# A change to a kernel

A Trainium2 kernel in raw Bass. Each change is traced through the code before it is run; then its result is given, and at the end why.

## The inputs

From the reference program:

~~~python
kernel_name = 'mk_gnn_resnorm_d4_gnn_r8_47b7a5'
~~~

The reference program's inputs, by name, type and shape:

~~~text
x: float32 [12500, 64]
src: int32 [412500]
dst: int32 [412500]
edge_attr_32: float32 [412500, 32]
edge_type_64: int32 [412500]
edge_weight1: float32 [412500, 1]
L0_gnn_basis: float32 [64, 64, 64]
L0_gnn_comp: float32 [64, 64]
L0_gnn_bias: float32 [64]
L0_gnn_res_w: float32 [64, 64]
L0_gnn_res_b: float32 [64]
L0_gnn_gamma: float32 [64]
L0_gnn_beta: float32 [64]
L1_gnn_W1: float32 [64, 128]
L1_gnn_b1: float32 [128]
L1_gnn_W2: float32 [128, 64]
L1_gnn_b2: float32 [64]
L2_gnn_mW1: float32 [160, 128]
L2_gnn_mb1: float32 [128]
L2_gnn_mW2: float32 [128, 64]
L2_gnn_mb2: float32 [64]
L2_gnn_uW1: float32 [128, 128]
L2_gnn_ub1: float32 [128]
L2_gnn_uW2: float32 [128, 64]
L2_gnn_ub2: float32 [64]
~~~

## The kernel

This version passes the check below. Parts that the changes do not touch are left out, as marked.

~~~python
import numpy as np
import concourse.bass as bass
from concourse import mybir
from contextlib import ExitStack
F32 = mybir.dt.float32
I32 = mybir.dt.int32
BF16 = mybir.dt.bfloat16
ALU = mybir.AluOpType
ACT = mybir.ActivationFunctionType
AX = mybir.AxisListType
N = 12500
E = 412500
P = 128
NT = 98
NP = NT * P
LAST = N - (NT - 1) * P
K = 24
KB = 26
EB = K * P
NB = 135
NR = 64
NQ = K // 4
ACCW = NP + P
NPAD = NB * EB - E
KL = -(-E // P) - (NB - 1) * K
# ... lines 26 to 49 stand in the diff
        def sb(name, shape, dt=F32):
            return ctx.enter_context(nc.sbuf_tensor(name, shape, dt))
        def dram(name, shape, dt=F32):
            return nc.dram_tensor(name, shape, dt).ap()
        Yd = dram("Yd", (NP, NR * 64))
        Td = dram("Td", (NP, 64))
        Ud = dram("Ud", (NP, 64))
# ... lines 57 to 63 stand in the diff
        basei = sb("basei", [P, NB + 1], I32)
        basea = sb("basea", [P, NA + 1], I32)
        basef = sb("basef", [P, NA + 1])
        X = sb("X", [P, NT * 64])
        Z = sb("Z", [P, NT * 65])
        deg = sb("deg", [P, NT])
        flagi = sb("flagi", [1, 1], I32)
        pcol = sb("pcol", [P, 1])
        halfi = sb("halfi", [1, 2 * NB + 4], I32)
        slot = sb("slot", [P, NA])
# ... lines 74 to 76 left out
        acc = sb("acc", [P, ACCW])
        vb = sb("vb", [P, 10 * 128])
        wA = sb("wA", [P, 256])
        wB = sb("wB", [P, 512])
        wC = sb("wC", [P, 512])
        big = sb("big", [P, 4 * KB * P])
        G = [big[:, j * KB * P:(j + 1) * KB * P] for j in range(2)]
        OH = [big[:, (j + 2) * KB * P:(j + 3) * KB * P] for j in range(2)]
        mt = [sb(f"mt{j}", [P, MA], I32) for j in range(2)]
        ix = [sb(f"ix{j}", [P, KA], I32) for j in range(2)]
        rel = [sb(f"rel{j}", [P, K]) for j in range(2)]
        PT_ = ctx.enter_context(nc.psum_tensor("ps", [P, 4096], F32))
        PS = [PT_[:, 512 * i:512 * (i + 1)] for i in range(8)]
# ... lines 90 to 93 left out
        def bc_f(v, t=NT, f=64):
            return v.unsqueeze(2).to_broadcast([P, t, f])
        def bc_t(v, t, f):
            return v.unsqueeze(1).to_broadcast([P, t, f])
        stored = ctx.enter_context(nc.semaphore("stored"))
        DENSE = {}
        def phase(names, body):
# ... lines 101 to 107 left out
            DENSE.update({n: ctx.enter_context(nc.semaphore(n)) for n in names if n not in DENSE})
            with ExitStack() as s:
                body(DENSE, s.enter_context(nc.Block()), s)
        used = []
        GENERAL = ["sa", "sb", "st", "sv", "su", "sn", "sz", "sl", "sq", "sr", "sx", "sw", "sk"]
        def edge_phase(names, body, *swdge):
# ... lines 114 to 126 stand in the diff
                turn(2 * i + 1, 1, i)
                turn(2 * i + 2, 0, i + 1)
            turn(count - 2, 1, count // 2 - 1)
            turn(count - 1, 0, count // 2)
        def at(b, n):
            return type(b) is int and b == n
        def reg(e, v):
            return v if type(v) is int else e.snap(v)
        def chain(eng, sem):
            n = [0]
            def link(ins):
                n[0] += 1
                ins.then_inc(sem, 1)
                eng.wait_ge(sem, n[0])
# ... lines 141 to 144 left out
        def ytab(sm, block, s):
            def loc(name, shape, dt=F32):
                return s.enter_context(nc.sbuf_tensor(name, shape, dt))
# ... lines 148 to 155 left out
            R3 = [R[q][:, :].rearrange("p (r o) -> p r o", o=64) for q in range(3)]
            da, di = acc[:, 0:NCA], acc[:, NCA:2 * NCA].bitcast(I32)
            lo_, hi_ = acc[:, NCA:2 * NCA], acc[:, 2 * NCA:3 * NCA]
            d0i, df = acc[:, 2 * NCA:3 * NCA + 1].bitcast(I32), Z[:, 0:NCA + 1]
# ... lines 160 to 167 stand in the diff
                return PS[c][:, :].rearrange("p (o r) -> p r o", r=64)
            def store(e, t):
                for h in range(2):
                    u = 2 * t + h
# ... lines 172 to 175 left out
            def _(e):
                def load(g):
                    t0, n = GRP[g]
                    if g >= 2:
                        e.wait_ge(sm["sp"], 7 * (g - 1))
                    for h in (LO, HI):
                        e.dma_start(xt[g % 2][h, 0:n * P], xT[:, t0 * P:(t0 + n) * P]).then_inc(sm[f"x{g % 2}"], 16)
                for q in range(4):
                    e.dma_start(big[0:64, 2048 * q:2048 * (q + 1)], basis[:, 2048 * q:2048 * (q + 1)]).then_inc(sm[f"wq{q}"], 16)
                load(0)
# ... lines 186 to 192 stand in the diff
                e.sem_inc(sm["go"], 1)
                e.dma_start(di, dstp).then_inc(sm["d"], 16)
                e.dma_start(d0i, d0.to_broadcast([P, NCA + 1])).then_inc(sm["d"], 16)
                for t in range(NT):
# ... lines 197 to 202 left out
            def _(e):
                link = chain(e, sm["sp"])
                flags = chain(e, sm["fl"])
                outside = (lambda: nc.gpsimd.tensor_copy(da, di),
# ... lines 207 to 211 left out
                           lambda: nc.gpsimd.tensor_tensor(da, da, da, ALU.mult),
                           lambda: nc.gpsimd.tensor_scalar(da, da, (W / 2) ** 2, None, ALU.is_gt),
                           lambda: nc.gpsimd.tensor_scalar(lo_, lo_, -0.5, None, ALU.is_lt),
# ... lines 215 to 220 stand in the diff
                    e.wait_ge(sm[f"x{g % 2}"], 32 * (g // 2 + 1))
                    if g >= 2:
                        e.wait_ge(sm["m"], 8 * (GRP[g - 2][0] + 4))
# ... lines 224 to 227 left out
                    link(nc.gpsimd.tensor_tensor(xr[HI, a], v[HI, a], xh[HI, a], ALU.subtract))
                    link(nc.gpsimd.tensor_copy(xA[g % 2][HI, a], xr[HI, a]))
                    link(nc.gpsimd.tensor_tensor(xr[HI, a], xr[HI, a], xA[g % 2][HI, a], ALU.subtract))
# ... lines 231 to 240 stand in the diff
                for o in range(64):
                    if o % 16 == 0:
                        e.wait_ge(sm[f"wq{o // 16}"], 16)
# ... lines 244 to 262 left out
            def evac(e, par, sem, copy, tiles):
                e.wait_ge(sm["ws"], 9)
                for t in tiles:
                    for c in range(par, 8, 2):
# ... lines 267 to 270 left out
                        copy(st[u % 4][:, (c % 4) * 512:(c % 4) * 512 + 512], PS[c][:, :]).then_inc(sm[sem], 1)
            @block.vector
            def _(e):
                nc.vector.memset(ones[:, :], 1.0)
                for c in range(9):
                    if c < 8:
                        e.wait_ge(sm["w0"], c + 1)
                        nc.vector.tensor_tensor(Wt[c], wps(c), R3[0][:, :, 8 * c:8 * c + 8],
                                                ALU.subtract).then_inc(sm["w1"], 1)
                    if c:
                        o = slice(8 * c - 8, 8 * c)
                        e.wait_ge(sm["w2"], c)
                        nc.vector.tensor_tensor(Wt[c - 1][LO], Wt[c - 1][LO], R3[1][LO, :, o],
                                                ALU.subtract).then_inc(sm["w3"], 1)
                nc.vector.tensor_copy(R[2][HI, :], R[0][HI, :]).then_inc(sm["ws"], 1)
                evac(e, 0, "cv", nc.vector.tensor_copy, range(8))
# ... lines 287 to 300 stand in the diff
                nc.vector.tensor_scalar(flagi[:, :], PS[0][0:1, 0:1], float(NPA), None, ALU.subtract)
            @block.scalar
            def _(e):
                e.dma_start(cT, compT).then_inc(sm["wc"], 16)
# ... lines 305 to 310 left out
                for c in range(10):
                    if c < 8:
                        e.wait_ge(sm["we"], c + 1)
                        nc.scalar.activation(R3[0][:, :, 8 * c:8 * c + 8], wps(c), ACT.Copy).then_inc(sm["w0"], 1)
                    if 1 <= c < 9:
                        e.wait_ge(sm["w1"], c)
                        nc.scalar.activation(R3[1][:, :, 8 * c - 8:8 * c], Wt[c - 1], ACT.Copy).then_inc(sm["w2"], 1)
                    if c >= 2:
                        e.wait_ge(sm["w3"], c - 1)
                        nc.scalar.activation(R3[2][LO, :, 8 * c - 16:8 * c - 8], Wt[c - 2][LO], ACT.Copy).then_inc(sm["ws"], 1)
                evac(e, 1, "ca", lambda d, sr: nc.scalar.activation(d, sr, ACT.Copy), range(NT))
                e.wait_ge(sm["v"], 16 * len(loads))
        phase(["wq0", "wq1", "wq2", "wq3", "wc", "we", "l", "go", "v", "sl", "w0", "w1", "w2", "w3", "ws", "x0", "x1", "sp", "d", "fl", "fc", "fm", "m", "cv", "ca", "y0", "y1", "y2", "y3"], ytab)
        def typed_pass(sm, block, s):
# ... lines 325 to 351 stand in the diff
            def sync(e):
# ... lines 353 to 375 stand in the diff
                        e.wait_ge(sm["pe"], reg(e, b))
# ... lines 377 to 398 stand in the diff
                    e.wait_ge(sm[f"m{j}"], loaded)
                    nc.vector.scalar_tensor_tensor(out=ix[j][:, :], in0=mt[j][:, 0:KA], scalar=float(NR),
                                                   in1=mt[j][:, KA:2 * KA], op0=ALU.mult, op1=ALU.add).then_inc(sm["ix"], 1)
# ... lines 402 to 406 left out
                    nc.vector.tensor_tensor(rl[j][:, :], mt[j][:, 2 * KA:3 * KA], mt[j][:, 3 * KA:3 * KA + 1].to_broadcast([P, KA]),
                                            ALU.subtract).then_inc(sm["pr"], 1)
                    e.wait_ge(sm["pr"], n)
                    nc.vector.scalar_tensor_tensor(out=two(vw[j][:, :]), in0=two(vw[j][:, :]), scalar=float(NT),
# ... lines 411 to 417 stand in the diff
                                            bc_f(vw[j][:, KA:2 * KA][:, k], m, NT), ALU.is_equal)
                    nc.vector.tensor_tensor(olo[r][:, 0:m, :], bc_t(iof[:, 0:P], m, P),
                                            bc_f(cl[j][:, KA:2 * KA][:, k], m, P), ALU.is_equal).then_inc(sm[f"gb{g}"], 1)
                def add(b, j):
                    at = e.value_load(basea[0:1, bass.ds(b, 1)], min_val=0, max_val=N)
                    dst = acc[0:65, bass.ds(at, P)]
# ... lines 424 to 526 stand in the diff
                            if c < PC_N:
                                nc.scalar.activation(wz[:, PC[c], 0:64], z3[:, PC[c], :], ACT.Copy).then_inc(sm["s1"], 1)
                            if c:
                                e.wait_ge(sm["s2"], c)
# ... lines 531 to 543 stand in the diff
                            if c >= 2:
                                e.wait_ge(sm["s5"], c - 1)
                            nc.vector.tensor_tensor(rest[c % 2], z3[:, PC[c], :], wz[:, PC[c], 0:64],
                                                    ALU.subtract).then_inc(sm["s2"], 1)
                        if c:
# ... lines 549 to 609 stand in the diff
        def choose(sm, block, fast, slow):
            engines = {"sync": block.sync, "gpsimd": block.gpsimd, "vector": block.vector,
                       "tensor": block.tensor, "scalar": block.scalar}
# ... lines 613 to 622 left out
        def general(sm, table, typed, wide, stores=0):
            F = P if wide else 65 if typed else 64
# ... lines 625 to 632 left out
            def chunks(e, f):
# ... lines 634 to 700 left out
            def vector(e):
                ready = chain(e, sm["sz"])
# ... lines 703 to 710 left out
                    def link(ins):
                        n[0] += 1
                        ins.then_inc(sm["sr"], 1)
                        e.wait_ge(sm["sr"], c * L + n[0])
# ... lines 715 to 744 left out
                def g(t):
                    e.wait_ge(sm["st"], t + (NB * K + 1))
                    dst = acc[0:F, bass.ds(t * P, P)]
# ... lines 748 to 750 left out
        PT = 14
        NPC = NT // PT
        PC = [slice(p * PT, (p + 1) * PT) for p in range(NPC)]
        def ln_vector(e, link, sm, src, d, sq, pre=None):
# ... lines 755 to 774 left out
        def dense0(sm, block, s):
            xt = OH[0][:, 0:1536].rearrange("p (a n) -> p a n", a=3)
            tr = OH[0][0:64, 1536:3072].rearrange("p (a n) -> p a n", a=3)
# ... lines 778 to 787 left out
            def at(p):
                return -(-PT * (p + 1) // 4) - 1
# ... lines 790 to 1100 left out
        def wide(sm, block, s):
# ... lines 1102 to 1117 left out
            def sync(e):
# ... lines 1119 to 1123 left out
                def load(b, j):
                    e.dma_start(dr[:, :], dstr[b].to_broadcast([HR, K * P])).then_inc(sm["dq"], 16)
                    e.dma_start(te[j][HR:P, :], efT[b].rearrange("f c n -> f (c n)")).then_inc(sm[f"f{j}"], 16)
                def turn(b, j, i):
                    if type(b) is not int or b + 2 < NB:
                        e.wait_ge(sm[f"g{j}"], 16 * K * i + 16 * K)
                        e.wait_ge(sm["rel"], reg(e, b + 1))
                        indices(b + 2, j)
                        e.wait_ge(sm["x2"], reg(e, b + 2))
                        load(b + 2, j)
# ... lines 1134 to 1143 left out
            def gpsimd(e):
                def turn(b, j, i):
                    if not at(b, 0):
                        e.wait_ge(sm["x2"], reg(e, b))
                    e.wait_ge(sm[f"m{j}"], 16 * i + 16)
                    e.sem_inc(sm["pool"], 1)
                    last, n = at(b, NB - 1), reg(e, b + 1)
                    for k in range(KL if last else K):
                        if k == 14:
                            e.wait_ge(sm["p0"], n)
                            e.sem_inc(sm["pool"], 1)
                        e.indirect_dma_start(gv[j][:, k, :], None, Pd,
                                             bass.IndirectOffsetOnAxis(ap=mt[j][:, k:k + 1], axis=0)
                                             ).then_inc(sm[f"g{j}"], 16)
                short_blocks(e, turn, NB)
            def vector(e):
                e.sem_inc(sm["x2"], 1)
                nc.vector.tensor_copy(ioP, io[:, :]).then_inc(sm["io"], 1)
# ... lines 1162 to 1191 left out
                def add(b, n):
                    at = e.value_load(basei[0:1, bass.ds(b, 1)], min_val=0, max_val=N)
                    e.wait_ge(sm["tr"], n)
                    dst = acc[:, bass.ds(at, P)]
                    nc.vector.tensor_tensor(dst, dst, turned, ALU.add).then_inc(sm["acc"], 1)
                def turn(b, j, i):
                    first, last, b = at(b, 0), at(b, NB - 1), reg(e, b)
                    n = reg(e, b + 1)
                    if not last:
                        prep(1 - j, 16 * (i + 1 + j), reg(e, b + 2), 16 * b + 32)
                    e.wait_ge(sm[f"g{j}"], 16 * K * i + 16 * (KL if last else K))
                    gather(0, j, n)
                    if last:
                        middle(0, n)
                        add_parts(b)
                        add(b - 1, b)
                        low(0, n)
                        return
                    gather(1, j, n)
                    middle(0, n)
                    gather(2, j, n)
                    if not first:
                        add_parts(b)
                    middle(1, n)
                    if not first:
                        add(b - 1, b)
                    low(0, n)
                    middle(2, n)
                    low(1, n)
                    low(2, n)
                    targets(1 - j)
# ... lines 1223 to 1228 left out
            def scalar(e):
                def load(b, j):
                    for h in range(2):
                        at = e.value_load(halfi[0:1, bass.ds(2 * b + h, 1)], min_val=0, max_val=N)
                        e.dma_start(qw[j][h][0:HR, :], Qd[bass.ds(at, HR), :]).then_inc(sm[f"f{j}"], 16)
# ... lines 1234 to 1239 left out
                def turn(b, j, i):
                    n = reg(e, b + 1)
                    high(0, n)
                    if at(b, NB - 1):
                        middle(0, n)
                        return
                    high(1, n)
                    middle(0, n)
                    high(2, reg(e, b + 2))
                    middle(1, n)
                    middle(2, n)
                    if type(b) is not int or b + 2 < NB:
                        load(b + 2, j)
# ... lines 1253 to 1255 left out
            def tensor(e):
# ... lines 1257 to 1272 left out
                    nc.tensor.transpose(turned, total[:, :], idt[:, :]).then_inc(sm["tr"], 1)
                def turn(b, j, i):
                    first, last, b = at(b, 0), at(b, NB - 1), reg(e, b)
                    nxt = 1 if at(b, NB - 2) else 0 if last else ST
                    n = reg(e, b + 1)
                    if not first:
                        turned_sum(b)
                    for q in range(1 if last else ST):
                        e.wait_ge(sm[f"o{q}"], n)
                        agg(j, q, KL if last else K)
                        if q == 0 and nxt:
                            e.wait_ge(sm[f"f{1 - j}"], 48 * (i + j) + 48)
                        if q < nxt:
                            pre(1 - j, q)
# ... lines 1287 to 1295 left out
        def dense2(sm, block, s):
# ... lines 1297 to 1305 left out
            def at(p):
                return -(-PT * (p + 1) // 4) + 2
# ... lines 1308 to 1316 left out
            def _(e):
                e.wait_ge(sm["w"], 64)
                def first(g):
# ... lines 1320 to 1326 left out
                def second(g):
# ... lines 1328 to 1366 left out
            def _(e):
                link = chain(e, sm["d"])
                def one(g):
# ... lines 1370 to 1374 left out
                    nc.vector.tensor_tensor(c[:, 0:n, 64:128], c[:, 0:n, 64:128], r, ALU.add).then_inc(sm["c1"], 1)
# ... lines 1376 to 1404 left out
                for p in range(NPC):
                    nc.vector.tensor_tensor(x3[:, PC[p], :], z3[:, PC[p], :], bc_f(st2[:, PC[p]], PT),
                                            ALU.mult).then_inc(sm["tv"], 1)
            @block.scalar
            def _(e):
                e.wait_ge(sm["w"], 64)
                def two(g):
# ... lines 1412 to 1415 left out
                    nc.scalar.activation(cT[g % 2][:, 0:n * P], PS[2 + g % 2][:, 0:n * P], ACT.Copy).then_inc(sm["c2"], 1)
# ... lines 1417 to 1423 left out
                for g in range(NG + 5):
# ... lines 1425 to 1428 left out
                    for p in range(NPC):
                        if g == at(p) + 2:
                            ln_scalar(e, sm, z3, sq3, p)
# ... lines 1432 to 1444 stand in the diff
            f"{n}{q}" for n in ("p", "x", "hi", "y", "c", "o") for q in range(3)], wide, "g0", "g1", "si")
        phase(["w", "o", "p1", "p2", "p3", "p4", "c1", "c2", "c3", "c4", "cp", "d", "v", "r", "ld", "lq",
               "sv", "tv"], dense2)
# ... lines 1448 to 1451 left out
def kernel(**inputs):
# ... lines 1453 to 1455 left out
    src, dst, typ = (_blocks(g[n], f) for n, f in (("src", np.arange(NPAD + 2 * EB) * 97 % N), ("dst", FAR),
# ... lines 1457 to 1463 left out
    base = np.zeros((1, NB + 1), np.int32)
    base[0, :NB] = g["dst"][::EB]
    base[0, NB] = N
    basa = np.full((1, NA + 1), N, np.int32)
    basa[0, :NA] = g["dst"][::KA * P]
    d0 = np.full((max((NB + 2) * K, (NA + 2) * KA) + 1,), N, np.int32)
# ... lines 1470 to 1472 left out
    arrays = {
        "x": xp.reshape(NT, P, 64).transpose(1, 0, 2).reshape(P, NT * 64),
        "xT": xp.T,
        "meta": np.concatenate([src, typ, dst, np.broadcast_to(d0b[:, None, :], (NB + 2, P, K + 1))], axis=2),
        "metaA": np.concatenate([srcA, typA, dstA, np.broadcast_to(d0a[:, None, :], (NA + 2, P, KA + 1)),
                                 _blocks(g["edge_weight1"], 0, NA, KA).view(np.int32)], axis=2),
# ... lines 1479 to 1486 stand in the diff
        "base": base,
        "basa": basa,
        "ident": np.eye(P, dtype=np.float32),
        "iota": np.tile(np.arange(P, dtype=np.float32), (P, 1)),
# ... lines 1491 to 1518 left out
~~~

## The check

Each version is built for the chip and then run in the instruction-level simulator with its race detector on. The run must end, and the outputs must be finite and agree with the reference within bounds. A version can fail by a data race, a semaphore race, a deadlock, NaN or inf, wrong values, a read of memory that it has not written, or a refusal by the build. The simulator fills memory that was never written with NaN and refuses most reads of bytes that still belong to an earlier tile. The race detector takes semaphore waits and drains, with what follows from them, as order. Queue order serves between TensorE's matmuls and transposes, except in the row-tile case below; on another engine it does not order a compute instruction's write after an earlier compute instruction's read, whatever the distance. It also counts as data races, when nothing orders them, two engines on one PSUM bank and 32-partition quadrant, reads included; two matmuls from different row tiles of one tiling mode into one bank and quadrant; and two Pool instructions in which different Q7 cores both read or both write the same 16 partitions, the cores being counted from each operand's start partition. A wait on an engine's compute instruction covers its earlier compute instructions. Most reads of SBUF or PSUM bytes last written under another tensor's name are refused, padding included.

## Change 1, to the kernel above

~~~diff
--- before.py
+++ after.py
@@ -26,24 +26,24 @@
 FAR = 1 << 20
 NCH = NB * K
 MW = 4 * K + 1
-KA = 25
+KA = 30
 NA = -(-E // (P * KA))
 LA = -(-E // P) - (NA - 1) * KA
 NPA = NA * KA * P - E
 NCA = NA * KA
 MA = 5 * KA + 1
 W = 5
-D = KA * W
+D = P
 HD = NT // 2 * D
-GN = 4
-GC = KA // GN
-GM = KA - (GN - 1) * GC
-TR = -(-KA // 3)
-RS = GM * ((W + 1) * NT + P)
+GC = 6
+GN = KA // GC
+TR = KA // 3
+TH = TR // 2
+RS = GC * ((W + 1) * NT + P)
 PC_N = 7
 GRP = [(g * 4, min(4, NT - g * 4)) for g in range((NT + 3) // 4)]
 EPS = 1e-5
-def build(nc, x, xT, meta, metaA, dstp, d0, d0s, jrow, half, dstr, wgt, efT, base, basa, ident, iota, basis, compT, l0v, res_wT,
+def build(nc, x, xT, meta, metaA, dstp, d0, half, dstr, wgt, efT, base, basa, ident, iota, basis, compT, l0v, res_wT,
           W1, l1b1, W2, l1b2, mW1, mb1, mW2, mb2, uW1, ub1, uW2, ub2, out):
     ctx = ExitStack()
     with ctx:
@@ -57,7 +57,7 @@
         Pd = dram("Pd", (NP, P))
         Qd = dram("Qd", (NP + P, P))
         Ad = dram("Ad", (NP + P, P))
-        Aj = [dram(f"Aj{j}", (NA // 2 + 1, P, 2 * HD), BF16) for j in range(2)]
+        Aj = [dram(f"Aj{j}", (NA // 2, P, 2 * HD), BF16) for j in range(2)]
         idt = sb("idt", [P, P])
         io = sb("io", [P, P])
         ones = sb("ones", [P, P])
@@ -114,13 +114,22 @@
             own = {n: ctx.enter_context(nc.semaphore(f"p{len(used)}_{n}")) for n in ("sg", "sh", "sc") + swdge}
             used.append(own)
             phase(GENERAL + names, lambda sm, block, s: body(sm | own, block, s))
-        def blocks(e, turn, count, between=None):
+        def pairs(e, turn, count, between=None):
             turn(0, 0, 0)
             if between:
                 between()
-            with e.Fori(0, count // 2, 1) as i:
-                turn(2 * i + 1, 1, i)
+            turn(1, 1, 0)
+            with e.Fori(0, count // 2 - 1, 1) as i:
                 turn(2 * i + 2, 0, i + 1)
+                turn(2 * i + 3, 1, i + 1)
+        def short_pairs(e, turn, count):
+            turn(0, 0, 0)
+            turn(1, 1, 0)
+            with e.Fori(0, count // 2 - 2, 1) as i:
+                turn(2 * i + 2, 0, i + 1)
+                turn(2 * i + 3, 1, i + 1)
+            turn(count - 2, 0, count // 2 - 1)
+            turn(count - 1, 1, count // 2 - 1)
         def short_blocks(e, turn, count):
             turn(0, 0, 0)
             with e.Fori(0, count // 2 - 1, 1) as i:
@@ -160,8 +169,8 @@
             cnt = st1[:, 0:1]
             bas = big[0:64, 0:8192].rearrange("b (o i) -> b o i", i=P)
             cT = wA[0:64, 0:64]
-            sl, sj = wB[0:D, 0:2 * NA].bitcast(I32), wB[0:D, 2 * NA:2 * NA + 1]
-            sa, sb_ = wC[0:D, 0:NA], wC[0:D, NA:2 * NA]
+            width = wC[:, 0:NA]
+            first_of = acc[:, 3 * NCA + 1:3 * NCA + 1 + NA]
             H = 2048
             LO, HI = slice(0, 64), slice(64, P)
             def wps(c):
@@ -186,7 +195,7 @@
                 load(1)
                 loads = [(pcol[:, :], iota[0:1, :].rearrange("a b -> b a")), (basea[:, :], basa.to_broadcast([P, NA + 1])),
                          (basei[:, :], base.to_broadcast([P, NB + 1])),
-                         (sl, d0s), (sj, jrow), (io[:, :], iota), (idt[:, :], ident), (halfi[:, :], half), (X[:, :], x)]
+                         (io[:, :], iota), (idt[:, :], ident), (halfi[:, :], half), (X[:, :], x)]
                 for d, sr in loads:
                     e.dma_start(d, sr).then_inc(sm["l"], 16)
                 e.wait_ge(sm["l"], 16 * len(loads))
@@ -215,6 +224,12 @@
                            lambda: nc.gpsimd.tensor_scalar(hi_, hi_, -0.5, None, ALU.is_lt),
                            lambda: nc.gpsimd.tensor_tensor(da, da, lo_, ALU.add),
                            lambda: nc.gpsimd.tensor_tensor(da, da, hi_, ALU.add),
+                           lambda: nc.gpsimd.tensor_copy(first_of, basea[:, 0:NA]),
+                           lambda: nc.gpsimd.tensor_tensor(lo_.rearrange("p (b k) -> p b k", k=KA),
+                                                           df[:, 0:NCA].rearrange("p (b k) -> p b k", k=KA),
+                                                           bc_f(first_of, NA, KA), ALU.subtract),
+                           lambda: nc.gpsimd.tensor_scalar(lo_, lo_, P - W + 0.5, None, ALU.is_gt),
+                           lambda: nc.gpsimd.tensor_tensor(da, da, lo_, ALU.add),
                            lambda: nc.gpsimd.tensor_scalar(da, da, 0.5, None, ALU.is_gt))
                 for g, (t0, n) in enumerate(GRP):
                     a = slice(0, n * P)
@@ -231,10 +246,12 @@
                     link(nc.gpsimd.tensor_copy(xB[g % 2][HI, a], xr[HI, a]))
                     if g == 4:
                         e.wait_ge(sm["d"], 32)
-                    if 4 <= g < 17:
+                        e.wait_ge(sm["go"], 1)
+                    if 4 <= g < 4 + len(outside):
                         flags(outside[g - 4]())
                 e.wait_ge(sm["fc"], 1)
                 nc.gpsimd.memset(acc[:, :], 0.0)
+                nc.gpsimd.memset(Z[:, :], 0.0)
             @block.tensor
             def _(e):
                 e.wait_ge(sm["wc"], 16)
@@ -287,14 +304,10 @@
                 e.wait_ge(sm["go"], 1)
                 link = chain(e, sm["sl"])
                 link(nc.vector.tensor_copy(basef[:, :], basea[:, :]))
-                nc.vector.scalar_tensor_tensor(out=sa, in0=sl[:, 0:NA], scalar=sj, in1=basef[0:D, 0:NA], op0=ALU.add,
-                                               op1=ALU.subtract)
-                link(nc.vector.tensor_tensor(sb_, sl[:, NA:2 * NA], sl[:, 0:NA], ALU.subtract))
-                link(nc.vector.tensor_scalar(sb_, sb_, sj, None, ALU.is_gt))
-                link(nc.vector.scalar_tensor_tensor(out=sa, in0=sa, scalar=1.0, in1=sb_, op0=ALU.add, op1=ALU.mult))
-                nc.vector.tensor_scalar(slot[0:D, :], sa, 1.0, None, ALU.subtract)
+                link(nc.vector.tensor_tensor(width, basef[:, 1:NA + 1], basef[:, 0:NA], ALU.subtract))
+                nc.vector.tensor_scalar(slot[:, :], width, pcol[:, :], None, ALU.is_gt)
                 evac(e, 0, "cv", nc.vector.tensor_copy, range(8, NT - 8))
-                e.wait_ge(sm["fl"], 13)
+                e.wait_ge(sm["fl"], 17)
                 nc.vector.tensor_reduce(cnt, da, AX.X, ALU.add).then_inc(sm["fc"], 1)
                 evac(e, 0, "cv", nc.vector.tensor_copy, range(NT - 8, NT))
                 e.wait_ge(sm["fm"], 1)
@@ -325,27 +338,24 @@
             table = Yd.rearrange("n (r o) -> (n r) o", o=64)
             def loc(name, shape, dt=F32):
                 return s.enter_context(nc.sbuf_tensor(name, shape, dt))
-            gv = [big[:, KA * 65 * j:KA * 65 * (j + 1)].rearrange("p (k f) -> p k f", f=65) for j in range(2)]
-            o0, o1 = KA * 130, KA * 130 + KA * P
+            gv = [v.rearrange("p (k f) -> p k f", f=65) for v in (big[:, 0:KA * 65], loc("gv1", [P, KA * 65])[:, :])]
+            o0, o1 = KA * 65, KA * 65 + KA * P
             oh = big[:, o0:o1].rearrange("p (k n) -> p k n", n=P)
             aj = [Z[:, 0:HD].bitcast(BF16), big[:, o1:o1 + HD].bitcast(BF16)]
-            aw = [a.rearrange("p (c k d) -> p c k d", c=NT, k=KA) for a in aj]
+            aw = [a.rearrange("p (c d) -> p c d", d=D) for a in aj]
+            pl = [loc(f"pl{j}", [1, KA], I32)[:, :] for j in range(2)]
             ring = [loc(f"ring{j}", [P, RS], BF16) for j in range(2)]
-            one = [ring[j][:, 0:GM * W * NT].rearrange("p (k v) -> p k v", v=W * NT) for j in range(2)]
-            oex = [ring[j][:, GM * W * NT:GM * (W + 1) * NT].rearrange("p (k v) -> p k v", v=NT) for j in range(2)]
-            olo = [ring[j][:, GM * (W + 1) * NT:RS].rearrange("p (k v) -> p k v", v=P) for j in range(2)]
+            one = [ring[j][:, 0:GC * W * NT].rearrange("p (k v) -> p k v", v=W * NT) for j in range(2)]
+            oex = [ring[j][:, GC * W * NT:GC * (W + 1) * NT].rearrange("p (k v) -> p k v", v=NT) for j in range(2)]
+            olo = [ring[j][:, GC * (W + 1) * NT:RS].rearrange("p (k v) -> p k v", v=P) for j in range(2)]
             rl = [loc(f"rl{j}", [P, KA]) for j in range(2)]
             cl = [loc(f"cl{j}", [P, 2 * KA], I32) for j in range(2)]
             vw = [loc(f"vw{j}", [P, 2 * KA]) for j in range(2)]
-            TL = -(-LA // 3)
-            chunks = [slice(GC * g, GC * (g + 1) if g < GN - 1 else KA) for g in range(GN)]
-            def copied(b, t):
-                return 3 * b + t // 3 + 1
+            chunks = [slice(GC * g, GC * (g + 1)) for g in range(GN)]
             ag = [PS[0][0:65, P * j:P * (j + 1)] for j in range(2)]
             pw = [PS[0][:, 2 * P + KA * j:2 * P + KA * (j + 1)] for j in range(2)]
             iof = PS[1][:, 0:W * NT]
-            trip = [PT_[:, 1024 + 1536 * q:2560 + 1536 * q].rearrange("p (s x) -> p s x", s=3)[:, :, 0:W * NT].rearrange(
-                "p s (d c) -> p c s d", c=NT) for q in range(2)]
+            bank = [PS[2 + q][:, 0:W * NT].rearrange("p (d c) -> p c d", c=NT) for q in range(6)]
             wgt_ = [mt[j][:, MA - KA:MA].bitcast(F32) for j in range(2)]
             def two(v):
                 return v.rearrange("p (s k) -> p s k", k=KA)
@@ -353,23 +363,21 @@
                 def load(b, j):
                     e.dma_start(mt[j][:, :], metaA[b]).then_inc(sm[f"m{j}"], 16)
                 def store(b, j, i):
-                    if at(b, NA - 1):
-                        e.wait_ge(sm[f"av{(TL - 1) % 3}"], copied(b, TL - 1))
-                    else:
-                        e.wait_ge(sm[f"av{(TR - 1) % 3}"], reg(e, copied(b, TR - 1)))
+                    e.wait_ge(sm["cc"], KA * b + LA if at(b, NA - 1) else reg(e, KA * b + KA))
                     e.dma_start(Aj[j][i], aj[j]).then_inc(sm[f"o{j}"], 16)
                 def turn(b, j, i):
                     if type(b) is not int or b + 2 < NA:
                         b = reg(e, b)
                         e.wait_ge(sm["pw"], reg(e, b + 1))
+                        e.wait_ge(sm["pl"], reg(e, b + 1))
                         load(b + 2, j)
                     store(b, j, i)
                 load(0, 0)
                 load(1, 1)
-                short_blocks(e, turn, NA)
+                short_pairs(e, turn, NA)
                 for j in range(2):
-                    e.wait_ge(sm[f"m{j}"], 16 * (NA // 2 + 1 - j))
-                    e.wait_ge(sm[f"o{j}"], 16 * (NA // 2 + 2 - j))
+                    e.wait_ge(sm[f"m{j}"], 16 * (NA // 2))
+                    e.wait_ge(sm[f"o{j}"], 16 * (NA // 2 + 1))
             def gpsimd(e):
                 def turn(b, j, i):
                     if not at(b, 0):
@@ -377,22 +385,22 @@
                     e.wait_ge(sm["ix"], reg(e, b + 1))
                     e.sem_inc(sm["pool"], 1)
                     first, last = at(b, 0), at(b, NA - 1)
-                    done = reg(e, 3 * b)
+                    done = reg(e, TH * b)
                     for k in range(LA if last else KA):
-                        if k == 19 and not first:
-                            e.wait_ge(sm["cm1"], done)
+                        if k == 23 and not first:
+                            e.wait_ge(sm["cm0"], done)
                             e.sem_inc(sm["pool"], 1)
                         e.indirect_dma_start(
                             gv[j][:, k, 0:64], None, table,
                             bass.IndirectOffsetOnAxis(ap=ix[j][:, k:k + 1], axis=0)).then_inc(sm[f"g{j}"], 16)
-                short_blocks(e, turn, NA)
+                short_pairs(e, turn, NA)
             def vector(e):
                 for h in range(4):
                     n = min(P, W * NT - P * h)
                     nc.vector.tensor_scalar(iof[:, P * h:P * h + n], io[:, 0:n], float(P * h), None,
                                             ALU.add).then_inc(sm["io"], 1)
-                nc.vector.memset(oex[1][:, GM - 1, :], 0.0).then_inc(sm["io"], 1)
-                nc.vector.memset(olo[1][:, GM - 1, :], 0.0).then_inc(sm["io"], 1)
+                nc.vector.memset(oex[1][:, GC - 1, :], 0.0).then_inc(sm["io"], 1)
+                nc.vector.memset(olo[1][:, GC - 1, :], 0.0).then_inc(sm["io"], 1)
                 for j in range(2):
                     nc.vector.memset(gv[j][:, :, 64:65], 1.0).then_inc(sm["io"], 1)
                 def prep(b, j, loaded, n):
@@ -411,7 +419,7 @@
                                                    in1=bc_t(cl[j][:, 0:KA], 2, KA), op0=ALU.mult,
                                                    op1=ALU.add).then_inc(sm["vw"], 1)
                 def group(j, g, n):
-                    r, k = g % 2, chunks[g]
+                    r, k = (j + g) % 2, chunks[g]
                     m = k.stop - k.start
                     nc.vector.tensor_tensor(one[r][:, 0:m, :], bc_t(iof, m, W * NT), bc_f(vw[j][:, k], m, W * NT), ALU.is_equal)
                     nc.vector.tensor_tensor(oex[r][:, 0:m, :], bc_t(iof[:, 0:NT], m, NT),
@@ -424,103 +432,118 @@
                     nc.vector.tensor_tensor(dst, dst, ag[j], ALU.add).then_inc(sm["acc"], 1)
                 def weight(j):
                     nc.vector.tensor_copy(pw[j], wgt_[j]).then_inc(sm["pw"], 1)
+                def places(j):
+                    nc.vector.tensor_tensor(pl[j], mt[j][0:1, 3 * KA:4 * KA], mt[j][0:1, 3 * KA:3 * KA + 1].to_broadcast([1, KA]),
+                                            ALU.subtract).then_inc(sm["pl"], 1)
                 def turn(b, j, i):
                     first, last, b = at(b, 0), at(b, NA - 1), reg(e, b)
-                    n, c0, c1, c2 = reg(e, b + 1), reg(e, 3 * b), reg(e, 3 * b + 1), reg(e, 3 * b + 2)
+                    n, seen = reg(e, b + 1), [reg(e, TH * b + g) for g in range(GN)]
                     kn = LA if last else KA
-                    if not first:
-                        e.wait_ge(sm["cm0"], c0)
+                    def columns(g):
+                        if GC * g < kn:
+                            if g or not first:
+                                e.wait_ge(sm["cm0"], seen[g])
+                            group(j, g, n)
                     e.wait_ge(sm["vw"], n)
-                    group(j, 0, n)
+                    columns(0)
                     if not first:
                         e.wait_ge(sm["mul"], b)
                     if not last:
                         prep(b + 1, 1 - j, 16 * (i + 1 + j), reg(e, b + 2))
-                    e.wait_ge(sm["cm0"], c1)
-                    group(j, 1, n)
+                    columns(1)
                     e.wait_ge(sm["pe"], n)
                     nc.vector.tensor_tensor(oh[:, 0:kn, :], bc_t(iof[:, 0:P], kn, P), bc_f(rl[j][:, 0:kn], kn, P), ALU.is_equal)
-                    e.wait_ge(sm["cm2"], c1)
-                    group(j, 2, n)
+                    columns(2)
                     if not first:
                         add(b - 1, 1 - j)
                     if not last:
                         weight(1 - j)
-                    e.wait_ge(sm["cm1"], c2)
-                    group(j, 3, n)
+                        if not first:
+                            e.wait_ge(sm["cc"], reg(e, KA * b))
+                        places(1 - j)
+                    columns(3)
+                    columns(4)
+                    if first:
+                        nc.vector.memset(big[:, o1:o1 + HD], 0.0).then_inc(sm["zj"], 1)
                     e.wait_ge(sm[f"g{j}"], 16 * KA * i + 16 * kn)
                     nc.vector.tensor_tensor(gv[j][:, 0:kn, 0:64], gv[j][:, 0:kn, 0:64], bc_f(pw[j][:, 0:kn], kn, 64),
                                             ALU.mult).then_inc(sm["mul"], 1)
                 e.wait_ge(sm["io"], 8)
                 prep(0, 0, 16, 1)
                 weight(0)
-                short_blocks(e, turn, NA)
+                places(0)
+                short_pairs(e, turn, NA)
                 e.wait_ge(sm["pe"], NA + 1)
-                add(NA - 1, 0)
+                add(NA - 1, 1)
             def tensor(e):
                 e.sem_inc(sm["pe"], 1)
                 def turn(b, j, i):
                     first, last, b = at(b, 0), at(b, NA - 1), reg(e, b)
-                    n, done = reg(e, b + 1), [reg(e, 3 * b + h) for h in range(4)]
+                    n, free = reg(e, b + 1), [reg(e, KA * b + 3 * (t - 1)) for t in range(TR)]
                     for k in range(LA if last else KA):
-                        g, t = min(k // GC, GN - 1), k // 3
-                        c = k - GC * g
-                        r = g % 2
-                        q = 2 + 3 * ((j + t) % 2) + k % 3
+                        g, c, t = k // GC, k % GC, k // 3
+                        r = (j + g) % 2
+                        q = 2 + 3 * (t % 2) + k % 3
                         if c == 0:
                             e.wait_ge(sm[f"gb{g}"], n)
-                        if k % 3 == 0:
-                            if t >= 2 or not first:
-                                e.wait_ge(sm[f"av{(t - 2) % 3}"], done[(t - 2) // 3 + 1])
+                        if k % 3 == 0 and (t >= 2 or not first):
+                            e.wait_ge(sm["cc"], free[t])
                         nc.tensor.matmul(PS[q][:, 0:W * NT], olo[r][:, c, :], one[r][:, c, :], start=True, stop=False)
-                        pr, pc = (r, c - 1) if c else (1 - r, GC - 1 if g else GM - 1)
+                        pr, pc = (r, c - 1) if c else (1 - r, GC - 1)
                         mm = nc.tensor.matmul(PS[q][:, 0:NT], olo[pr][:, pc, :], oex[pr][:, pc, :], start=False, stop=True)
                         if k % 3 == 2 or k == (LA if last else KA) - 1:
-                            mm.then_inc(sm[f"cm{t % 3}"], 1)
+                            mm.then_inc(sm[f"cm{t % 2}"], 1)
                     e.wait_ge(sm["mul"], n)
                     kn = LA if last else KA
                     for k in range(kn):
                         mm = nc.tensor.matmul(ag[j], gv[j][:, k, :], oh[:, k, :], start=(k == 0), stop=(k == kn - 1))
                     mm.then_inc(sm["pe"], 1)
-                short_blocks(e, turn, NA)
+                short_pairs(e, turn, NA)
             def scalar(e):
                 e.sem_inc(sm["o0"], 16)
                 e.sem_inc(sm["o1"], 16)
                 def turn(b, j, i):
-                    done = [reg(e, 3 * b + h) for h in (1, 2, 3)]
+                    kn, first, second, b = LA if at(b, NA - 1) else KA, at(b, 0), at(b, 1), reg(e, b)
+                    ready, copied = [reg(e, TH * b + h + 1) for h in range(TH)], KA * b
+                    if second:
+                        e.wait_ge(sm["zj"], 1)
                     e.wait_ge(sm[f"o{j}"], 16 * i + 16)
-                    for t in range(TL if at(b, NA - 1) else TR):
-                        e.wait_ge(sm[f"cm{t % 3}"], done[t // 3])
-                        m = min(3, KA - 3 * t)
-                        nc.scalar.activation(aw[j][:, :, 3 * t:3 * t + m, :], trip[(j + t) % 2][:, :, 0:m, :],
-                                             ACT.Copy).then_inc(sm[f"av{t % 3}"], 1)
-                short_blocks(e, turn, NA)
+                    e.sem_inc(sm["ro"], 1)
+                    e.wait_ge(sm["pl"], reg(e, b + 1))
+                    e.sem_inc(sm["rp"], 1)
+                    for k in range(kn):
+                        t = k // 3
+                        if k % GC == 0:
+                            v = nc.values_load_multi_w_load_instructions(
+                                pl[j][0:1, k:k + GC], engines=[mybir.EngineType.Activation], min_val=0, max_val=P - W,
+                                skip_runtime_bounds_check_because="the flag sends blocks with other places to the general path")[1]
+                        if k % 3 == 0:
+                            e.wait_ge(sm[f"cm{t % 2}"], ready[t // 2])
+                        if k or not first:
+                            e.wait_ge(sm["cc"], copied + k)
+                        nc.scalar.activation(aw[j][:, :, bass.ds(v[k % GC], W)], bank[3 * (t % 2) + k % 3], ACT.Copy).then_inc(sm["cc"], 1)
+                short_pairs(e, turn, NA)
             choose(sm, block, {"sync": sync, "gpsimd": gpsimd, "vector": vector, "tensor": tensor, "scalar": scalar},
                    general(sm, table, True, False))
         def conv(table, tag, stores):
             def body(sm, block, s):
                 wz = big[:, 0:NT * 96].bitcast(BF16).rearrange("p (t f) -> p t f", f=192)
-                HB = HD + P - D
-                b0 = NT * 96 + HB // 2
+                b0 = NT * 96 + HD // 2
                 buf = [big[:, NT * 96:b0].bitcast(BF16),
-                       s.enter_context(nc.sbuf_tensor(f"cb{tag}0", [P, HB], BF16))[:, :],
-                       s.enter_context(nc.sbuf_tensor(f"cb{tag}1", [P, HB], BF16))[:, :],
-                       Z[:, 0:HB // 2].bitcast(BF16)]
+                       s.enter_context(nc.sbuf_tensor(f"cb{tag}0", [P, HD], BF16))[:, :],
+                       s.enter_context(nc.sbuf_tensor(f"cb{tag}1", [P, HD], BF16))[:, :],
+                       Z[:, 0:HD // 2].bitcast(BF16)]
                 rest = [s.enter_context(nc.sbuf_tensor(f"cr{tag}{j}", [P, PT * 64], F32))[:, :].rearrange("p (t f) -> p t f", f=64)
                         for j in range(2)]
-                tt = [s.enter_context(nc.sbuf_tensor(f"ct{tag}{j}", [P, 64], F32)) for j in range(2)]
-                tp = [s.enter_context(nc.sbuf_tensor(f"cp{tag}{j}", [P, 192], BF16)) for j in range(2)]
-                sel = [s.enter_context(nc.sbuf_tensor(f"cs{tag}{j}", [P, D], BF16)) for j in range(2)]
+                tt = [s.enter_context(nc.sbuf_tensor(f"ct{tag}{j}", [P, 64], F32))[:, :] for j in range(2)]
                 pa = [PS[j][:, 0:192] for j in range(2)]
-                pt = [PS[2 + j][0:64, 0:D] for j in range(2)]
+                pt = [PS[2 + j][0:64, 0:P] for j in range(2)]
                 def load(e, h, b, j, i):
                     u = 2 * j + h
-                    if type(b) is int:
-                        e.wait_ge(sm["zf"], 3)
                     e.wait_ge(sm["fr"], 2 * b + (h + 1))
                     e.dma_start(buf[u][:, 0:HD], Aj[j][i][:, HD * h:HD * (h + 1)]).then_inc(sm[f"w{u}"], 16)
                 def sync(e):
-                    blocks(e, lambda b, j, i: load(e, 0, b, j, i), NA)
+                    pairs(e, lambda b, j, i: load(e, 0, b, j, i), NA)
                 def scalar(e):
                     def split():
                         for c in range(PC_N + 1):
@@ -531,13 +554,11 @@
                                 nc.scalar.activation(wz[:, PC[c - 1], 64:128], rest[(c - 1) % 2], ACT.Copy).then_inc(sm["s3"], 1)
                         e.wait_ge(sm["s1"], PC_N)
                         e.wait_ge(stored, stores)
-                        e.wait_ge(sm["zf"], 4)
-                    blocks(e, lambda b, j, i: load(e, 1, b, j, i), NA, split)
+                        e.wait_ge(sm["s2"], PC_N)
+                    pairs(e, lambda b, j, i: load(e, 1, b, j, i), NA, split)
                 def vector(e):
-                    e.sem_inc(sm["ce"], 16)
+                    e.sem_inc(sm["ce"], 2)
                     e.sem_inc(sm["ct"], 2)
-                    for u in range(3):
-                        nc.vector.memset(buf[u][:, HD:HB], 0.0).then_inc(sm["zf"], 1)
                     for c in range(PC_N + 1):
                         if c < PC_N:
                             e.wait_ge(sm["s1"], c + 1)
@@ -549,61 +570,46 @@
                             e.wait_ge(sm["s3"], c)
                             nc.vector.tensor_tensor(wz[:, PC[c - 1], 128:192], rest[(c - 1) % 2], wz[:, PC[c - 1], 64:128],
                                                     ALU.subtract).then_inc(sm["s5"], 1)
-                    e.wait_ge(sm["s2"], PC_N)
-                    e.wait_ge(stored, stores)
-                    nc.vector.memset(buf[3][:, HD:HB], 0.0).then_inc(sm["zf"], 1)
                     def add(b, j):
                         at = e.value_load(basea[0:1, bass.ds(b, 1)], min_val=0, max_val=N)
                         e.wait_ge(sm["tr"], b + 3)
                         e.wait_ge(sm["ct"], b + 2)
-                        dst = acc[0:64, bass.ds(at, D)]
+                        dst = acc[0:64, bass.ds(at, P)]
                         nc.vector.tensor_tensor(dst, dst, pt[j], ALU.add).then_inc(sm["ct"], 1)
                     def turn(b, j, i):
                         if type(b) is not int or b:
                             add(b - 1, 1 - j)
-                        t, p = tt[j][0:D, :], tp[j][0:D, :]
                         e.wait_ge(sm["tr"], b + 1)
-                        nc.vector.tensor_scalar(sel[j][0:D, :], io[0:D, 0:D], slot[0:D, bass.ds(b, 1)], None,
-                                                ALU.is_equal).then_inc(sm["ce"], 1)
                         e.wait_ge(sm["fr"], 2 * b + 6)
-                        nc.vector.tensor_copy(t, pa[j][0:D, 0:64]).then_inc(sm["ce"], 1)
-                        for q in (1, 2):
-                            e.wait_ge(sm["ce"], 8 * b + (17 + q))
-                            nc.vector.tensor_tensor(t, t, pa[j][0:D, 64 * q:64 * q + 64], ALU.add).then_inc(sm["ce"], 1)
-                        for q in (0, 1):
-                            e.wait_ge(sm["ce"], 8 * b + (20 + 2 * q))
-                            nc.vector.tensor_copy(p[:, 64 * q:64 * q + 64], t).then_inc(sm["ce"], 1)
-                            e.wait_ge(sm["ce"], 8 * b + (21 + 2 * q))
-                            nc.vector.tensor_tensor(p[:, 128:192] if q else t, t, p[:, 64 * q:64 * q + 64],
-                                                    ALU.subtract).then_inc(sm["ce"], 1)
-                    blocks(e, turn, NA)
-                    add(NA - 1, 0)
+                        nc.vector.tensor_reduce(tt[j], pa[j].rearrange("p (s f) -> p f s", s=3), AX.X,
+                                                ALU.add).then_inc(sm["cr"], 1)
+                        e.wait_ge(sm["cr"], b + 1)
+                        nc.vector.tensor_scalar(tt[j], tt[j], slot[:, bass.ds(b, 1)], None, ALU.mult).then_inc(sm["ce"], 1)
+                    pairs(e, turn, NA)
+                    add(NA - 1, 1)
                 def tensor(e):
                     e.sem_inc(sm["tr"], 2)
                     e.sem_inc(sm["fr"], 4)
-                    e.wait_ge(sm["zf"], 3)
                     def place(b, j):
-                        e.wait_ge(sm["ce"], 8 * b + 24)
+                        e.wait_ge(sm["ce"], b + 3)
                         e.wait_ge(sm["ct"], b + 1)
-                        for q in range(3):
-                            last = nc.tensor.matmul(pt[j], tp[j][0:D, 64 * q:64 * q + 64], sel[j][0:D, :],
-                                                    start=(q == 0), stop=(q == 2))
-                        last.then_inc(sm["tr"], 1)
+                        e.sem_inc(sm["rt"], 1)
+                        nc.tensor.transpose(pt[j], tt[j], idt[:, :]).then_inc(sm["tr"], 1)
                     def turn(b, j, i):
-                        e.wait_ge(sm["ce"], 8 * b + 4)
+                        e.wait_ge(sm["ce"], b + 1)
                         for h in range(2):
                             e.wait_ge(sm[f"w{2 * j + h}"], 16 * i + 16)
                             for c in range(NT // 2):
                                 t = NT // 2 * h + c
                                 if type(b) is int and t % PT == 0:
                                     e.wait_ge(sm["s5"], t // PT + 1)
-                                last = nc.tensor.matmul(pa[j], buf[2 * j + h][:, D * c:D * c + P], wz[:, t, :],
+                                last = nc.tensor.matmul(pa[j], buf[2 * j + h][:, D * c:D * c + D], wz[:, t, :],
                                                         start=(t == 0), stop=(t == NT - 1))
                             last.then_inc(sm["fr"], 1)
                             if h == 0 and (type(b) is not int or b):
                                 place(b - 1, 1 - j)
-                    blocks(e, turn, NA, lambda: e.wait_ge(sm["zf"], 4))
-                    place(NA - 1, 0)
+                    pairs(e, turn, NA)
+                    place(NA - 1, 1)
                 choose(sm, block, {"sync": sync, "vector": vector, "tensor": tensor, "scalar": scalar},
                        general(sm, table, False, False, stores))
             return body
@@ -1432,13 +1438,13 @@
                 e.wait_ge(sm["sv"], 1)
                 roots(e, sm, 1, st2[:, :])
                 roots(e, sm, 2, st2[:, :])
-        edge_phase(["m0", "m1", "o0", "o1", "ix", "pool", "mul", "pe", "io", "pw", "pr", "vw", "acc"] + [
-            f"{n}{t}" for n, c in (("cm", 3), ("av", 3), ("gb", 4)) for t in range(c)], typed_pass, "g0", "g1")
+        edge_phase(["m0", "m1", "o0", "o1", "ix", "pool", "mul", "pe", "io", "pw", "pr", "vw", "acc", "pl", "cc", "zj", "ro", "rp"] + [
+            f"{n}{t}" for n, c in (("cm", 2), ("gb", GN)) for t in range(c)], typed_pass, "g0", "g1")
         phase(["w", "x0", "x1", "x2", "one", "cv", "pe", "rl", "y", "bd", "bq", "ss", "sc", "at2", "zx", "d", "v", "r", "ld", "lq",
                "dg", "tv", "o", "at", "ac"], dense0)
-        edge_phase(["w0", "w1", "w2", "w3", "fr", "s1", "s2", "s3", "s5", "zf", "ce", "ct", "tr"], conv(Td, 0, 16 * NPC))
+        edge_phase(["w0", "w1", "w2", "w3", "fr", "s1", "s2", "s3", "s5", "cr", "rt", "ce", "ct", "tr"], conv(Td, 0, 16 * NPC))
         phase(["w", "zw", "o", "p", "q", "t", "h", "z", "c", "a"], dense1)
-        edge_phase(["w0", "w1", "w2", "w3", "fr", "s1", "s2", "s3", "s5", "zf", "ce", "ct", "tr"], conv(Ud, 1, 16 * (NPC + 13)))
+        edge_phase(["w0", "w1", "w2", "w3", "fr", "s1", "s2", "s3", "s5", "cr", "rt", "ce", "ct", "tr"], conv(Ud, 1, 16 * (NPC + 13)))
         phase(["w", "zq", "oz", "ep", "eq", "o0", "o1", "o2", "pe", "ev", "xt", "xc", "pp", "d", "v", "r", "ld", "lq",
                "xb", "tv"], dense1b)
         edge_phase(["m0", "m1", "f0", "f1", "dq", "w", "io", "ot", "oh", "rel", "pool", "ag", "tr", "sm", "acc"] + [
@@ -1479,8 +1485,6 @@
         "d0": d0[None, :NCA + 1],
         "half": d0[None, :(NB + 2) * K:K // 2],
         "dstr": dst.transpose(0, 2, 1).reshape(NB + 2, 1, EB),
-        "d0s": np.concatenate([np.repeat(d0[o:o + NCA].reshape(NA, KA), W, axis=1).T for o in range(2)], axis=1),
-        "jrow": np.tile(np.arange(W, dtype=np.float32), KA)[:, None],
         "dstp": dstA[:NA].transpose(1, 0, 2).reshape(P, NCA),
         "wgt": _blocks(g["edge_weight1"], 0),
         "efT": ef.reshape(NB + 2, K, P, 32).transpose(0, 3, 1, 2),
~~~

### Trace

1. Hunks in order.
 - Constants: KA 25→30, D becomes P, and GC, GN, TR, TH, RS change.
 - `Aj` has NA // 2 rows.
 - `pairs` and `short_pairs` are added, and `blocks` goes.
 - ytab: `width`, `first_of`, the sync load list, four new flag ops, a Pool memset of `Z`, and a new `slot`.
 - typed_pass: `gv1`, `pl`, `bank`, ring parity `(j + g) % 2`, semaphores `cc`, `pl`, `zj`, `ro`, `rp`, and two `cm`.
 - conv: tails and `zf` go. A reduce, a mask and a PE transpose replace the selection matmuls.
 - Semaphore name lists and host arrays change to match.

2. Sizes. NA = ceil(412500/3840) = 108, which is even. LA = 3223 - 107*30 = 13. NCA = 3240, MA = 151, HD = 6272, RS = 4296.
 - `acc` in ytab reaches 9721 + 108 = 9829 of 12672, and `df` takes 3241 of Z's 6370.
 - In `big`: gv0 is 0..1950, `oh` 1950..5790, `aj[1]` 5790..12062, of 13312.
 - conv: 9408 + 3136 = 12544 also fits, and its local tensors shrink.
 - typed_pass locals grow about 5.4 KB, to about 26 KB. That is below conv's about 33 KB, so the peak does not rise there.

3. Loop shapes. `short_pairs`: b = 0, 1, then 52 trips give 2..105, then 106 and 107 with i = 53. `pairs`: 53 trips give 2..107. `Aj[j][i]` needs i ≤ 53 of 54 rows. Final waits of 16*54 on `m` and 16*55 on `o` (16 preset) match. The last adds use j = 1, right for b = 107. The wide phase keeps `short_blocks` with odd NB = 135.

4. ytab flags. Are there 17 links? The old thirteen plus copy, subtract, compare and add give 17, at g = 4..20 of 25 groups. Vector waits `fl` 17 only after tile 89, and group 22's split does not need `fc`, so there is no cycle. `basea` is read after `go`, which sync raises after its load wait. `lo_` is reused only after its earlier add, and each op waits through the chain.

5. The Z memset. Could another engine still read Z? `df` readers are chained and finished. Whether the omitted lines put other ytab buffers in Z's upper columns cannot be read here. Block ends separate it from typed_pass.

6. Ring reuse. Group parity is 0,1,0,1,0 for j = 0 and 1,0,1,0,1 for j = 1, so it alternates across blocks. Group g overwrites the ring of g-2, whose last column is also read by g-1's first carry matmul. `cm0` counts even triples, and triple 2(g-1) is g-1's first, giving TH*b + g. That equals `seen[g]`. For g = 0 the wait is 5b, which includes triple 8 of the previous block. The first carry reads `oex[1][GC-1]`, memset to zero.

7. PSUM banks. Triple t uses banks 2..4 or 5..7. `free[t]` = 30b + 3(t-1): t = 0 waits for 30b-3, exactly copies through triple 8 of the block before, and t = 1 waits for 30b. Scalar reads after `cm{t % 2}` reaches 5b + t//2 + 1. Hence no shared-bank access. PS[0] still alternates: PE writes `ag` after `mul`, and Vector touches `ag` and `pw` after `pe`.

8. Places. `places(1 - j)` in turn b overwrites values of block b-1. The wait `cc` ≥ 30b means every copy of b-1 completed, so its register loads did too. Scalar block b waits `pl` ≥ b+1, raised in turn b-1. Is there a cycle? Block b-1's copies need groups already issued and `pl` ≥ b, raised in turn b-2. It closes. Reload of `mt` waits `pl` and `pw`.

9. Range and stale columns. Each copy writes five columns at `v`; the buffer is otherwise left from block b-2. Could stale sums enter? Zero fill comes first (Z in ytab, `aj[1]` through `zj`). Sorted edges make windows follow each other if successive starts are at most `W` columns apart, which the flag tests. E = 33*N is consistent with self edges, though the input generator is not printed. Overlaps are ordered by `cc` ≥ copied + k, so the later window, holding the carry, wins. Columns at or past `width` get slot 0, and stale values are finite. The shared boundary node is carried into the next block's first window. Average span is 3840/33 ≈ 116, and the last start near 112 stays under 123 with several deviations; larger places raise the flag. In block 107 pad starts are N minus base, about 50, within bounds.

10. Gather and store. Pool waits `pe` ≥ b before reusing gv[j]; `pe` starts at 1, so block b-2 is done. `g` waits 480i + 16kn. The store waits `cc` 30b+30, or 3223 at the end, and Scalar refills after `o{j}` reaches 16i+16. All counts agree.

11. conv handshakes. `ce` starts at 2 and rises once per turn: tensor turn b needs b+1, meaning the reduce of b-2 is complete, so `pa[j]` is free. `place(b)` needs b+3, its own mask. `tr` starts at 2: turn b needs b+1 before rewriting `tt[j]`, and add(b-1) needs b+2. `ct` guards `pt[j]`. Vector's add(b-1) waits on a place that follows h = 0 of tensor turn b, itself needing `ce` from b-2: no cycle. `cr` orders reduce before the in-place multiply.

12. Z as buf[3]. Scalar's first load of it is in turn 1, after `split`, which waits `s1`, `stored` and `s2` at PC_N. All reads of z3 by Vector are thus complete. The removed `zf` guarded tails that no longer exist.

13. Operands. The fp32 transpose of [128, 64] into [64, 128] goes to PSUM. The reduce reads one PSUM input along a strided inner axis. The Trainium skill lets VectorE reach PSUM at fp32 and sets no unit-step condition on such a read. Scalar's bf16 output lands in SBUF at even byte addresses. `acc` ends at 12500 + 128 ≤ 12672.

14. Scalar registers. Five loads of six values in each of two unrolled turns ask for many registers; the allocator is not printed, so this stays a risk only.

15. Weighing. No printed count disagrees. The riskiest new access is Scalar's window copy at a loaded place over a buffer with old contents. The serial `cc` wait, zero fills and `slot` mask close it. Open items are the omitted Z users and registers. The forecast is a pass.

Verdict before the run: it passes the check (chance of passing: 70 in 100).

### Result

The version passed the check. It also gave the right result on a Trainium2 chip.

## Why change 1 passed

A near version failed with a data race:

~~~text
RaceCondition: Single-core race (core 0)
WRITE(Z) without proper synchronization with prior op WRITE(Z) which is Activation instruction #427, but this WRITE is only synchronized with Activation instructions through #426.
Prior Instruction I-8500 : ACT Activation out=[dt.bfloat16@Z_set:R[Activation_tmp_8498][[12740, 128], [128, 98], [1, 5]]] in=[dt.float32@ps_set+1024:[[4096, 128], [1, 98], [98, 5]], 0, 1, 0] func=ActivationFunctionType.Copy 
Current Instruction I-8505 : ACT Activation out=[dt.bfloat16@Z_set:R[Activation_tmp_8503][[12740, 128], [128, 98], [1, 5]]] in=[dt.float32@ps_set+1536:[[4096, 128], [1, 98], [98, 5]], 0, 1, 0] func=ActivationFunctionType.Copy 
~~~

From that version to this one (the hunks that bear on the fault; 7 others are left out):

~~~diff
--- before.py
+++ after.py
@@ -510,7 +504,7 @@
                 e.sem_inc(sm["o1"], 16)
                 def turn(b, j, i):
-                    kn, b = LA if at(b, NA - 1) else KA, b if type(b) is int else reg(e, b)
-                    done = [reg(e, TH * b + h + 1) for h in range(TH)]
-                    if at(b, 1):
+                    kn, first, second, b = LA if at(b, NA - 1) else KA, at(b, 0), at(b, 1), reg(e, b)
+                    ready, copied = [reg(e, TH * b + h + 1) for h in range(TH)], KA * b
+                    if second:
                         e.wait_ge(sm["zj"], 1)
                     e.wait_ge(sm[f"o{j}"], 16 * i + 16)
@@ -525,8 +519,8 @@
                                 skip_runtime_bounds_check_because="the flag sends blocks with other places to the general path")[1]
                         if k % 3 == 0:
-                            e.wait_ge(sm[f"cm{t % 2}"], done[t // 2])
-                        copy = nc.scalar.activation(aw[j][:, :, bass.ds(v[k % GC], W)], bank[3 * (t % 2) + k % 3], ACT.Copy)
-                        if k % 3 == 2 or k == kn - 1:
-                            copy.then_inc(sm[f"av{t % 2}"], 1)
+                            e.wait_ge(sm[f"cm{t % 2}"], ready[t // 2])
+                        if k or not first:
+                            e.wait_ge(sm["cc"], copied + k)
+                        nc.scalar.activation(aw[j][:, :, bass.ds(v[k % GC], W)], bank[3 * (t % 2) + k % 3], ACT.Copy).then_inc(sm["cc"], 1)
                 short_pairs(e, turn, NA)
             choose(sm, block, {"sync": sync, "gpsimd": gpsimd, "vector": vector, "tensor": tensor, "scalar": scalar},
~~~

The riskiest place is Scalar's window copy. `aw[j][:, :, bass.ds(v[k % GC], W)]` writes five columns at a loaded place, and consecutive windows can share columns. The later one must land last, because its bank also holds the previous tile's carry: `start=False, stop=True` adds `oex[pr]` into it.

Two lines keep this right: `e.wait_ge(sm["cc"], copied + k)` before each copy but the first, and `.then_inc(sm["cc"], 1)` on every copy. With `copied = KA * b`, copy k of block b starts after all 30b + k earlier copies have completed.

In the near version only the last copy of each triple raised `av`, and no copy waited for the copy just before it. The message names two Activation writes of `Z`, that is `aj[0]`, from `ps_set+1024` and `ps_set+1536`. Those are PS[2] and PS[3], `bank[0]` and `bank[1]`, the first two copies of an even triple. The second was "only synchronized with Activation instructions through #426", one short of the prior write, #427.

The deciding rule is the checker's and the message's: outside TensorE, queue order does not order a compute instruction's write after an earlier compute instruction's access. Register-held places also leave the overlap open. Whether the chip would reorder two ScalarE writes is not run. In this version the other waits on copies count `cc`; the near version's are among the hunks left out here.

The trace in hindsight. The forecast was right. Step 9 decided it: "Overlaps are ordered by `cc` ≥ copied + k" is the line that separates this version from the near one, and step 15 names that copy as the riskiest access. None of the steps fails. Recounted: 108 blocks, LA 13, 3223 copies at the end, `free[0]` = 30b-3, `seen[g]` = 5b + g, 17 flag links.

Step 5 rested on left-out lines for other users of `Z`; step 9 rested on an unprinted input generator for spans and self edges; step 14 left the register count open. The pass shows only that none of the three caused a failure for these inputs. The added `rt` increment between the waits and the transpose was not examined in step 11.

To carry over. When copies on ScalarE write windows at register-held places that may overlap, check that a semaphore wait or a drain orders each copy after the copy before it. An increment on only the last of a group leaves the writes within the group unordered among themselves for the race detector.
